# A change to a kernel

A Trainium2 kernel in raw Bass. Each change is traced through the code before it is run; then its result is given, and at the end why.

## The inputs

From the reference program:

~~~python
kernel_name = 'mk_hybrid_d1_jaxref_r8_f259c6'
~~~

The reference program's inputs, by name, type and shape:

~~~text
L0_attn_a_x: float32 [16, 256, 128]
L0_attn_a_head_dim_mask: int32 [128]
L0_attn_a_w_q: float32 [128, 128]
L0_attn_a_w_k: float32 [128, 128]
L0_attn_a_w_v: float32 [128, 128]
L0_attn_a_w_o: float32 [128, 128]
L0_attn_b_attn_W: float32 [128, 384]
L0_attn_b_attn_b: float32 [384]
L0_attn_b_out_W: float32 [128, 128]
L0_attn_b_out_b: float32 [128]
L0_ffn_router_w: float32 [128, 8]
L0_ffn_w1: float32 [8, 128, 512]
L0_ffn_b1: float32 [8, 512]
L0_ffn_w2: float32 [8, 512, 128]
L0_ffn_b2: float32 [8, 128]
L0_ffn_sw1: float32 [128, 512]
L0_ffn_sb1: float32 [512]
L0_ffn_sw2: float32 [512, 128]
L0_ffn_sb2: float32 [128]
~~~

## The kernel

This version passes the check below. Parts that the changes do not touch are left out, as marked.

~~~python
import math
from contextlib import ExitStack
import concourse.bass as bass
from concourse import mybir
ALU = mybir.AluOpType
ACT = mybir.ActivationFunctionType
AX = mybir.AxisListType
F32 = mybir.dt.float32
BF16 = mybir.dt.bfloat16
F32R = mybir.dt.float32r
I32 = mybir.dt.int32
U32 = mybir.dt.uint32
P = 128
SEQS, SEQ, D = 16, 256, 128
T = SEQS * SEQ
NT = T // P
PAIRS = SEQS // 2
E, F = 8, 512
FT = F // P
CAP = min(max(4, math.ceil(2 * 1.25 * T / E)), T)
CH = 2
CHUNKS = CAP // P // CH
NCH = E * CHUNKS
PIECES = T // (CH * P)
FRONT = (10, 10)
ITEMS = PIECES + NCH
SLOT_TILES = E * CHUNKS * CH
RING = 5
ROWS = 10
# ... lines 30 to 35 stand in the diff
TINY = 1.1920928955078125e-07
STEP, SPAN = 27, 5
QUERY_EXP, KEY_EXP = 52, -61
SHARED_SCALE = 0.1
HEADS, HD = 16, 8
GRP = HEADS // 4
LAYERS = 2
WB_LOADS = 11
QUAD = 4 * P
LEAD, SECOND, PLACED = 5, 8, 5
LIMITS, GATES = 7, 14
START = 4
BY_SP = 7
def need(eng, sem, value):
    if value > 0:
        eng.wait_ge(sem, value)
def piece_of(l, w):
    if w < FRONT[l]:
        return w
    return w - NCH if w >= FRONT[l] + NCH else None
def item_of_chunk(l, c):
    return ITEMS * l + FRONT[l] + c
def item_of_piece(l, p):
    return ITEMS * l + (p if p < FRONT[l] else p + NCH)
def valid(pair):
    return 0 <= pair < PAIRS
def shifted_group(i, h, g, by):
    q = GRP * h + g + by
    return i + q // (2 * GRP), q // GRP % 2, q % GRP
class Signals:
    pass
def build(nc, x_in, hd_mask, w_q, w_k, w_v, w_o, attn_W, attn_b, out_W, out_b, router_w,
          w1, b1, w2, b2, sw1, sb1, sw2, sb2, out):
    with ExitStack() as ctx:
        def sb(name, shape, dt=F32):
            return ctx.enter_context(nc.sbuf_tensor(name, shape, dt))
        def sem(name):
            return ctx.enter_context(nc.semaphore(name))
        x_slots = nc.dram_tensor("x_slots", [E * CAP, XR], F32).ap()
        y_rows = nc.dram_tensor("y_rows", [2 * T, D], F32).ap()
        qk_rows = nc.dram_tensor("qk_rows", [2, P, 2, 2, SEQ], F32).ap()
        mask_rows = nc.dram_tensor("mask_rows", [32, P], F32).ap()
        bank = [ctx.enter_context(nc.psum_tensor(f"bank{k}", [P, 512], F32)) for k in range(8)]
        ident = sb("ident", [P, P])
        before = sb("before", [P, P], BF16)
        ones_bf = sb("ones_bf", [P, P], BF16)
        rev = sb("rev", [P, E])
        neg_half = sb("neg_half", [P, 4])
        base_row = sb("base_row", [P, 32], BF16)
        first_slot = sb("first_slot", [P, E]); end_slot = sb("end_slot", [P, E])
        slot_id = sb("slot_id", [P, SLOT_TILES])
        wq = sb("wq", [P, D]); wk = sb("wk", [P, D]); wv = sb("wv", [P, D]); wo = sb("wo", [P, D])
        mask_i = sb("mask_i", [P, 1], I32); mask_f = sb("mask_f", [P, 1])
        wT = sb("wT", [P, 3, D])
        wo_m = sb("wo_m", [P, D])
        m_qk = sb("m_qk", [P, D])
        m_vo = sb("m_vo", [P, D])
        router = sb("router", [P, E])
        sw1_s = sb("sw1_s", [P, F]); sw2_s = sb("sw2_s", [P, FT, D])
        bias_rows = sb("bias_rows", [38, P]); bias_T = sb("bias_T", [P, 38])
        b2_b = sb("b2_b", [P, E, D]); sb2_b = sb("sb2_b", [P, D])
        x = sb("x", [P, NT, D])
        xnT_all = sb("xnT_all", [P, T])
        xr = sb("xr", [P, NT, XR])
# ... lines 100 to 102 left out
        xn = sb("xn", [P, 4, D])
        xnT = sb("xnT", [P, 2, SEQ]); v_s = sb("v_s", [P, 2, 2, D])
# ... lines 105 to 114 left out
        with ExitStack() as shared_place:
            y_all = shared_place.enter_context(nc.sbuf_tensor("y_all", [P, 2, NT, D], F32))
        bdk = sb("bdk", [P, 2, GRP, 4, SEQ], F32R)
        with ExitStack() as shared_place:
            xg_all = shared_place.enter_context(nc.sbuf_tensor("xg_all", [P, RING * CH * XR], F32))
            yo = shared_place.enter_context(nc.sbuf_tensor("yo", [P, RING, CH, D], F32))
        xg = xg_all[:, 0:RING * CH * D].rearrange("p (r i e) -> p r i e", r=RING, e=BLK)
        x_id = xg_all[:, RING * CH * D:].rearrange("p (r j k) -> p r j k", r=RING, j=CH)
# ... lines 123 to 131 left out
        on = sb("on", [P, 2, HEADS, HD]); onT = sb("onT", [P, SEQ]); osum = sb("osum", [P, 2, HEADS])
        x_cols = sb("x_cols", [P, 2, CH * P])
        xT_hl = sb("xT_hl", [P, 2, 2, CH * P], F32R)
        sw1_hl = sb("sw1_hl", [P, 2, F], F32R)
        w1_hl = [sb(f"w1_hl{k}", [P, 2, F], F32R) for k in range(2)]
        hT = sb("hT", [P, 2, FT, CH * P])
        w1_s = [sb(f"w1_s{k}", [P, F]) for k in range(2)]
        w2_s = [sb(f"w2_s{k}", [P, FT, D]) for k in range(2)]
        row_cur = sb("row_cur", [P, ROWS, CH], U32)
        yab = sb("yab", [P, 2, 4, D])
        v_ext = sb("v_ext", [P, 2, 2, HEADS, 32])
        negp = sb("negp", [P, 2, P])
        qkv_w = sb("qkv_w", [P, HEADS, 3, HD]); w3 = sb("w3", [P, 3, HEADS, HD]); ow = sb("ow", [P, D])
        bv_b = sb("bv_b", [P, HEADS, HD]); ob_b = sb("ob_b", [P, D]); bq_s = sb("bq_s", [P, 1])
        S = Signals()
        S.const_pool = sem("const_pool")
        S.const_dve = sem("const_dve")
        S.x_head = sem("x_head")
        S.x_second = sem("x_second")
        S.x_tail = sem("x_tail")
        S.w_in = sem("w_in")
        S.wqkv_in = sem("wqkv_in")
        S.w_moe_in = sem("w_moe_in")
        S.bias_in = sem("bias_in")
        S.bias_tr = sem("bias_tr")
        S.bias_set = sem("bias_set")
        S.w_tr = sem("w_tr")
        S.w_trs = sem("w_trs")
        S.wfold_mm = sem("wfold_mm")
        S.wfold = sem("wfold")
        S.zero_set = sem("zero_set")
        S.slots_zeroed = sem("slots_zeroed")
        S.rows_zeroed = sem("rows_zeroed")
        S.bdk_zeroed = sem("bdk_zeroed")
        S.key_mask = sem("key_mask")
        S.key_mask_in = sem("key_mask_in")
        S.query_mask = sem("query_mask")
        S.query_mask_out = sem("query_mask_out")
        S.ln_stats = sem("ln_stats")
        S.ln_mv = sem("ln_mv")
        S.ln_ve = sem("ln_ve")
        S.ln_rstd = sem("ln_rstd")
        S.xn_ready = sem("xn_ready")
        S.xn_tr = sem("xn_tr")
        S.xnT_ready = sem("xnT_ready")
        S.gv_done = sem("gv_done")
        S.gT_ready = sem("gT_ready")
        S.v_ready = sem("v_ready")
        S.scores_done = sem("scores_done")
        S.max_ready = sem("max_ready")
        S.probs_ready = sem("probs_ready")
        S.probs_tr = sem("probs_tr")
        S.pT_ready = sem("pT_ready")
        S.y_done = sem("y_done")
        S.rsum_ready = sem("rsum_ready")
        S.attn_added = sem("attn_added")
        S.ln2_stats = sem("ln2_stats")
        S.ln2_mv = sem("ln2_mv")
        S.ln2_ve = sem("ln2_ve")
        S.ln2_rstd = sem("ln2_rstd")
        S.ln_nb = sem("ln_nb")
        S.ln2_nb = sem("ln2_nb")
        S.ln_nm = sem("ln_nm")
        S.ln2_nm = sem("ln2_nm")
        S.xn2_ready = sem("xn2_ready")
        S.xn2_tr = sem("xn2_tr")
        S.xn2T_ready = sem("xn2T_ready")
        S.logits_done = sem("logits_done")
        S.lead = sem("lead")
        S.exped = sem("exped")
        S.second = sem("second")
        S.counts_done = sem("counts_done")
        S.placed = sem("placed")
        S.limits = sem("limits")
        S.gated = sem("gated")
        S.slots1 = sem("slots1")
        S.slots2_even = sem("slots2_even")
        S.slots2_odd = sem("slots2_odd")
        S.xg_used = sem("xg_used")
        S.row_set = sem("row_set")
        S.xT_hi = sem("xT_hi")
        S.xT_ready = sem("xT_ready")
        S.w1_hi = sem("w1_hi")
        S.sw1_split = sem("sw1_split")
        S.w1_split = sem("w1_split")
        S.bias_added = sem("bias_added")
        S.h_done = sem("h_done")
        S.h_ready = sem("h_ready")
        S.yo_done = sem("yo_done")
        S.yo_ready = sem("yo_ready")
        S.w1_in0 = sem("w1_in0")
        S.w1_in1 = sem("w1_in1")
        S.y_in0 = sem("y_in0")
        S.y_in1 = sem("y_in1")
        S.comb = sem("comb")
        S.y_used = sem("y_used")
        S.tail_scaled = sem("tail_scaled")
        S.diag_set = sem("diag_set")
        S.tail_mm = sem("tail_mm")
        S.tail_half_dve = sem("tail_half_dve")
        S.tail_dve = sem("tail_dve")
        S.stored = sem("stored")
        S.wb_in = sem("wb_in")
        S.init_b = sem("init_b")
        S.tb_done = sem("tb_done")
        S.tb_ready = sem("tb_ready")
        S.qk_done = sem("qk_done")
        S.qk32_ready = sem("qk32_ready")
        S.vb_done = sem("vb_done")
        S.vb_ready = sem("vb_ready")
        S.hilo_hi = sem("hilo_hi")
        S.hilo_done = sem("hilo_done")
        S.qks_stored0 = sem("qks_stored0")
        S.qks_stored1 = sem("qks_stored1")
        S.bdk_in0 = sem("bdk_in0")
        S.bdk_in1 = sem("bdk_in1")
        S.qc_in0 = sem("qc_in0")
        S.qc_in1 = sem("qc_in1")
        S.a_done = sem("a_done")
        S.amax_done = sem("amax_done")
        S.negT_done = sem("negT_done")
        S.neg_set = sem("neg_set")
        S.c_done = sem("c_done")
        S.exp_done = sem("exp_done")
        S.aff_done = sem("aff_done")
        S.pv_done = sem("pv_done")
        S.ot_ready = sem("ot_ready")
        S.otr_done = sem("otr_done")
        S.osum_ready = sem("osum_ready")
        S.on_ready = sem("on_ready")
        S.onT_done = sem("onT_done")
        S.onT_ready = sem("onT_ready")
        S.pr_done = sem("pr_done")
        S.xb_added = sem("xb_added")
        S.ob_added = sem("ob_added")
        S.v_set = sem("v_set")
        gat = [sem(f"loaded{k}") for k in range(RING)]
        sca = [sem(f"scattered{k}") for k in range(RING)]
        y_back = [sem(f"y_back{k}") for k in range(PAIRS)]
        slots2 = (S.slots2_even, S.slots2_odd)
# ... lines 272 to 277 left out
        diag_places = (v_ext[:, :, :, :, :].rearrange("p a k (h i) r -> p (a k h) (i r)", i=4),
                       oT[:, :, :].rearrange("p g (j q) -> p (g j) q", q=P))
        def diag(k):
            return diag_places[k // 16][:, k % 16, :]
        pe_bank = {6: bank[5], 7: bank[4]}
        def quad_pieces(l, q):
            return max(item_of_piece(l, 2 * q), item_of_piece(l, 2 * q + 1)) + 1
        def yb(w, l):
            if w < 4:
                return bank[(4, 6)[w % 2]]
            return bank[7 - w % 2]
        def counted(bk):
            return bk[:, 256:384].rearrange("p (t k e) -> p t k e", t=4, k=2)
        @block.sync
        def _(sp):
            sp.dma_start(x[:, 0:4, :], x_rows[:, 0:4, :]).then_inc(S.x_head, 16)
            sp.dma_start(x[:, 4:8, :], x_rows[:, 4:8, :]).then_inc(S.x_second, 16)
            sp.wait_ge(S.wqkv_in, 16 * 3)
            sp.wait_ge(S.w_in, 16 * 2)
            sp.dma_start(x[:, 8:NT, :], x_rows[:, 8:NT, :]).then_inc(S.x_tail, 16)
            sp.wait_ge(S.zero_set, 1)
            zeros = xg_all[:, :]
            sp.dma_start(x_slots.rearrange("(p a r) d -> p a (r d)", p=P, a=8), zeros.unsqueeze(1).broadcast_to([P, 8, RING * CH * XR])
                         ).then_inc(S.slots_zeroed, 16)
            sp.dma_start(sw1_s[:, :], sw1).then_inc(S.w_moe_in, 16)
            sp.dma_start(sw2_s[:, :, :], sw2.rearrange("(f p) d -> p f d", p=P)).then_inc(S.w_moe_in, 16)
            sp.dma_start(b2_b[:, :, :], b2.unsqueeze(0).broadcast_to([P, E, D])).then_inc(S.w_moe_in, 16)
            sp.dma_start(sb2_b[:, :], sb2.unsqueeze(0).broadcast_to([P, D])).then_inc(S.w_moe_in, 16)
            sp.dma_start(qkv_w[:, :, :, :].rearrange("p h c d -> p (h c d)"), attn_W).then_inc(S.wb_in, 16)
            for gg in range(2):
                for j in range(4):
                    sp.dma_start(ow[64 * gg + 16 * j:64 * gg + 16 * j + 16, :],
                                 out_W.rearrange("(a b j d) n -> a j b d n", a=2, b=2, j=4)[gg, j]).then_inc(S.wb_in, 16)
            sp.dma_start(ob_b[:, :], out_b.unsqueeze(0).broadcast_to([P, D])).then_inc(S.wb_in, 16)
            sp.dma_start(bv_b[:, :, :], attn_b.rearrange("(h c d) -> c h d", c=3, d=HD)[2:3].broadcast_to([P, HEADS, HD])
                         ).then_inc(S.wb_in, 16)
            def weights(ge):
                h, e = ge % 2, ge % E
                sm = (S.w1_in0, S.w1_in1)[h]
                if ge >= 2:
                    l, last = (ge - 2) // E, CHUNKS * ((ge - 2) % E) + CHUNKS - 1
                    sp.wait_ge(S.yo_done, item_of_chunk(l, last) + 1)
                    sp.wait_ge(S.w1_split, ge - 1)
                sp.dma_start(w1_s[h][:, :], w1[e:e + 1, :, :].rearrange("a p f -> p (a f)")).then_inc(sm, 16)
                sp.dma_start(w2_s[h][:, :, :], w2[e:e + 1, :, :].rearrange("a (f p) d -> p (a f) d", p=P)).then_inc(sm, 16)
            def load(l, c):
                g = NCH * l + c
                need(sp, S.xg_used, g - RING + 1)
# ... lines 326 to 332 stand in the diff
                sp.wait_ge(S.slots1, 512 * (l + 1))
                sp.wait_ge(S.slots2_even, 256 * (l + 1))
                sp.wait_ge(S.slots2_odd, 256 * (l + 1))
                for c in range(RING):
                    load(l, c)
                for c in range(NCH):
                    if c + RING < NCH:
                        load(l, c + RING)
                    if c % CHUNKS == 1 and CHUNKS < c < NCH - CHUNKS:
                        weights(E * l + c // CHUNKS + 1)
            def rows_back(l):
                for r in range(RING):
                    sp.wait_ge(sca[r], 32 * (NCH // RING) * (l + 1))
            y_in = (S.y_in0, S.y_in1)
            def y_load(p, c):
                need(sp, (S.comb, S.y_used)[c], p)
                rows = y_rows[c * T + QUAD * p:c * T + QUAD * (p + 1), :].rearrange("(q t) d -> q t d", q=P)
                sp.dma_start(yab[:, c, :, :], rows).then_inc(y_in[c], 16)
            def restack(t, par):
                n = 2 * t + par
                rows_stored, k_in, q_in = ((S.qks_stored0, S.bdk_in0, S.qc_in0), (S.qks_stored1, S.bdk_in1, S.qc_in1))[par]
                sp.wait_ge(S.hilo_done, n + 1)
                need(sp, k_in, 16 * 12 * t)
                need(sp, q_in, 64 * t)
                sp.dma_start(qk_rows[par], qks[:, par, :, :, :].bitcast(F32)).then_inc(rows_stored, 16)
                need(sp, S.c_done, 3 * GRP * (n - 1))
                sp.dma_start(qc[96:P, par, :, :].bitcast(F32).rearrange("p g (a q) -> p (g a) q", a=2), mask_rows.unsqueeze(1).broadcast_to([32, 2 * GRP, P])).then_inc(q_in, 16)
                sp.wait_ge(rows_stored, 16 * t + 16)
                rows = qk_rows[par].rearrange("(g r) a b t -> r g a b t", g=GRP)
                for part, half in enumerate((0, 1, 0)):
                    for j in range(4):
                        if n == 0 and 4 * part + j >= BY_SP:
                            continue
                        r = HD * j
                        sp.dma_start(bdk[32 * part + r:32 * part + r + HD, par, :, j, :].bitcast(F32), rows[r:r + HD, :, half, 1, :]
                                     ).then_inc(k_in, 16)
                if n == 0:
                    return
                for part, half in enumerate((0, 0, 1)):
                    sp.dma_start(qc[32 * part:32 * part + 32, par, :, :].bitcast(F32), rows[:, :, half, 0, :]).then_inc(q_in, 16)
            def attn_b_pair(i):
                for h in range(2):
                    if valid(i + 3):
                        y_load(i + 3, h)
                    if valid(i + 1):
                        restack(i + 1, h)
            weights(0)
            weights(1)
            sp.dma_start(y_rows.rearrange("(p a r) d -> p a (r d)", p=P, a=8), zeros[:, 0:8 * D].unsqueeze(1).broadcast_to([P, 8, 8 * D])
                         ).then_inc(S.rows_zeroed, 16)
            sp.wait_ge(S.rows_zeroed, 16)
            sp.dma_start(bdk[0:96, :, :, :, :].bitcast(F32).rearrange("p a g j t -> p (a g j t)"),
                         y_rows.rearrange("(p r) d -> p (r d)", p=P)[0:96]).then_inc(S.bdk_zeroed, 16)
            sp.wait_ge(S.bdk_zeroed, 16)
            sp.wait_ge(S.key_mask, KEY_MASK_STEPS)
            src = bdk[96:P, 0, 0, :, :].bitcast(F32).rearrange("p j t -> p (j t)").unsqueeze(1)
            for par in range(2):
                sp.dma_start(bdk[96:P, par, 1 - par:GRP, :, :].bitcast(F32).rearrange("p g j t -> p g (j t)"),
                             src.broadcast_to([32, GRP - 1 + par, 4 * SEQ])).then_inc(S.key_mask_in, 16)
            sp.wait_ge(S.query_mask, SPAN + 1)
            sp.dma_start(mask_rows, qc[96:P, 0, 0, 0:P].bitcast(F32)).then_inc(S.query_mask_out, 16)
            sp.wait_ge(S.query_mask_out, 16)
            sp.wait_ge(S.slots_zeroed, 16)
            chunk_loads(0)
            weights(E)
            weights(E + 1)
            rows_back(0)
            for p in range(2):
                for c in range(2):
                    y_load(p, c)
            for i in range(-1, PAIRS + 1):
                attn_b_pair(i)
            chunk_loads(1)
            rows_back(1)
            for q in range(PAIRS):
                for c in range(2):
                    rows = y_rows[c * T + QUAD * q:c * T + QUAD * (q + 1), :].rearrange("(p t) d -> p t d", p=P)
                    sp.dma_start(y_all[:, c, 4 * q:4 * q + 4, :], rows).then_inc(y_back[q], 16)
            for q in range(PAIRS):
                sp.wait_ge(S.tail_dve, q + 1)
                sp.dma_start(out_rows[:, 4 * q:4 * q + 4, :], x[:, 4 * q:4 * q + 4, :]).then_inc(S.stored, 16)
            sp.wait_ge(S.stored, 16 * PAIRS)
# ... lines 415 to 420 stand in the diff
                return ins.then_inc(S.const_pool, 1)
            const(pool.memset(ident[:, :], 0.0))
            const(pool.memset(before[:, :], 1.0))
            const(pool.memset(base_row[:, :], 0.0))
            const(pool.memset(neg_half[:, :], -0.5))
            pool.wait_ge(S.const_pool, 4)
            const(pool.affine_select(out=ident[:, :], in_=ident[:, :], compare_op=ALU.not_equal, fill=1.0,
                                     base=0, pattern=[[-1, P]], channel_multiplier=1))
            const(pool.affine_select(out=before[:, :], in_=before[:, :], compare_op=ALU.is_gt, fill=0.0,
                                     base=0, pattern=[[1, P]], channel_multiplier=-1))
            const(pool.memset(ones_bf[:, :], 1.0))
            const(pool.iota(rev[:, :], [[-1, E]], base=E, channel_multiplier=0, allow_small_or_imprecise_dtypes=True))
            const(pool.memset(base_row[0:2, 0:E], 1.0))
            pool.wait_ge(S.const_pool, 9)
            const(pool.iota(base_row[0:1, 0:E], [[-CAP, E]], base=-CAP, channel_multiplier=0, allow_small_or_imprecise_dtypes=True))
            const(pool.iota(base_row[0:1, E:2 * E], [[CAP, E]], base=0, channel_multiplier=0, allow_small_or_imprecise_dtypes=True))
            const(pool.iota(first_slot[:, :], [[CAP, E]], base=0, channel_multiplier=0, allow_small_or_imprecise_dtypes=True))
            const(pool.iota(end_slot[:, :], [[CAP, E]], base=CAP, channel_multiplier=0, allow_small_or_imprecise_dtypes=True))
            const(pool.iota(slot_id[:, :], [[CH * P, NCH], [P, CH]], base=0, channel_multiplier=1, allow_small_or_imprecise_dtypes=True))
            const(pool.iota(xr[:, :, D].rearrange("p (q j) -> p q j", j=4), [[QUAD, PAIRS], [1, 4]], base=0, channel_multiplier=4,
                            allow_small_or_imprecise_dtypes=True))
            const(pool.memset(xr[:, :, D + 1:XR], 0.0))
            assert n_const == N_CONST_POOL, n_const
            def key_masks():
                rows = bdk[96:P, 0, 0, 0, 0:P]
                pool.memset(rows.bitcast(F32), -2.0 ** (KEY_EXP + STEP * SPAN)).then_inc(S.key_mask, 1)
                for m in range(SPAN, 0, -1):
                    pool.wait_ge(S.key_mask, SPAN - m + 1)
                    pool.affine_select(out=rows, in_=rows, compare_op=ALU.is_ge, pattern=[[1, P]], channel_multiplier=-SPAN,
                                       base=4 * SPAN - m, fill=-2.0 ** (KEY_EXP + STEP * (m - 1)) if m > 1 else 0.0).then_inc(S.key_mask, 1)
                pool.wait_ge(S.key_mask, SPAN + 1)
                pool.affine_select(out=rows, in_=rows, compare_op=ALU.is_ge, pattern=[[0, P]], channel_multiplier=1,
                                   base=-4, fill=0.0).then_inc(S.key_mask, 1)
                pool.wait_ge(S.key_mask, SPAN + 2)
                pool.tensor_copy(bdk[96:P, 0, 0, 0, P:SEQ], rows).then_inc(S.key_mask, 1)
                pool.wait_ge(S.key_mask, SPAN + 3)
                pool.tensor_copy(bdk[96:P, 0, 0, 1:4, :], bdk[96:P, 0, 0, 0:1, :].broadcast_to([32, 3, SEQ])).then_inc(S.key_mask, 1)
                pool.wait_ge(S.key_mask, SPAN + 4)
            def key_ones():
                for j in range(4):
                    pool.affine_select(out=bdk[96:P, 0, 0, j, :], in_=bdk[96:P, 0, 0, j, :], compare_op=ALU.not_equal,
                                       pattern=[[0, SEQ]], channel_multiplier=1, base=-j, fill=1.0).then_inc(S.key_mask, 1)
                    pool.wait_ge(S.key_mask, SPAN + 5 + j)
            def query_masks():
                rows = qc[96:P, 0, 0, 0:P]
                pool.memset(rows.bitcast(F32), 0.0).then_inc(S.query_mask, 1)
                for l in range(SPAN):
                    pool.wait_ge(S.query_mask, l + 1)
                    pool.affine_select(out=rows, in_=rows, compare_op=ALU.not_equal, pattern=[[1, P]], channel_multiplier=-SPAN,
                                       base=4 * SPAN - l, fill=2.0 ** (QUERY_EXP - STEP * l)).then_inc(S.query_mask, 1)
                pool.wait_ge(S.query_mask, SPAN + 1)
            def rstd_of(q, n):
                pool.wait_ge(S.ln_mv, n)
                pool.tensor_scalar(ve[:, 4 * q:4 * q + 4], mv[:, 4 * q:4 * q + 4, 1], EPS, 1.0, ALU.add, ALU.mult).then_inc(S.ln_ve, 1)
                pool.wait_ge(S.ln_ve, n)
                pool.tensor_tensor(rstd[:, 4 * q:4 * q + 4], ve[:, 4 * q:4 * q + 4], neg_half[:, :], ALU.pow).then_inc(S.ln_rstd, 1)
            def shift_of(i):
                if i > 1:
                    pool.wait_ge(S.xn_ready, PAIRS + i)
                pool.tensor_scalar(nm[:, :], mv[:, 4 * i:4 * i + 4, 0], -1.0, 1.0, ALU.mult, ALU.mult).then_inc(S.ln_nm, 1)
                pool.wait_ge(S.ln_nm, i)
                pool.wait_ge(S.ln_rstd, PAIRS + i + 1)
                pool.tensor_tensor(nb[:, :], nm[:, :], rstd[:, 4 * i:4 * i + 4], ALU.mult).then_inc(S.ln_nb, 1)
            def shift2_of(i):
                need(pool, S.xn2_ready, PAIRS + i)
                pool.tensor_scalar(nm2[:, :], mv2[:, :, 0], -1.0, 1.0, ALU.mult, ALU.mult).then_inc(S.ln2_nm, 1)
                pool.wait_ge(S.ln2_nm, i + 1)
                pool.wait_ge(S.ln2_rstd, PAIRS + i + 1)
                pool.tensor_tensor(nb2[:, :], nm2[:, :], rstd2[:, :], ALU.mult).then_inc(S.ln2_nb, 1)
            def rstd2_of(n):
                pool.wait_ge(S.ln2_mv, n)
                if n > PAIRS + 1:
                    pool.wait_ge(S.xn2_ready, n - 1)
                pool.tensor_scalar(ve2[:, :], mv2[:, :, 1], EPS, 1.0, ALU.add, ALU.mult).then_inc(S.ln2_ve, 1)
                pool.wait_ge(S.ln2_ve, n)
                pool.tensor_tensor(rstd2[:, :], ve2[:, :], neg_half[:, :], ALU.pow).then_inc(S.ln2_rstd, 1)
            def dispatch(l, k):
                q, c, j = k // 8, k % 8 // 4, k % 4
                n, t = PAIRS * l + q, 4 * q + j
                if k % 4 == 0:
                    if c == 0:
                        pool.wait_ge(S.placed, PLACED * (n + 1))
                    elif n > 0:
                        pool.wait_ge(slots2[(n - 1) % 2], 64 * ((n - 1) // 2 + 1))
                if k == 0:
                    if l == 0:
                        pool.wait_ge(S.slots_zeroed, 16)
# ... lines 508 to 514 stand in the diff
                pool.wait_ge(S.yo_ready, item_of_chunk(l, c) + 1)
                pool.wait_ge(S.row_set, g + 1)
                if c == 0:
                    if l == 0:
                        pool.wait_ge(S.bdk_zeroed, 16)
                    else:
# ... lines 521 to 527 stand in the diff
                pool.wait_ge(S.const_pool, N_CONST_POOL)
                pool.wait_ge(S.ln_rstd, 1)
                key_masks()
                rstd_of(1, 2)
                pool.wait_ge(S.ln_rstd, 2)
                key_ones()
                query_masks()
                for q in range(2, 7):
                    rstd_of(q, q + 1)
                rstd2_of(1)
                rstd_of(7, 8)
                rstd2_of(2)
                k = 0
                def row():
                    nonlocal k
                    dispatch(0, k)
                    k += 1
                for i in range(2, PAIRS):
                    n = 2 * i
                    if i > 2:
                        pool.wait_ge(S.probs_tr, n + 1)
                        row()
                        pool.wait_ge(S.gv_done, min(n + 3, SEQS))
                        row()
                    pool.wait_ge(S.y_done, n + 1)
                    row()
                    pool.wait_ge(S.probs_tr, n + 2)
                    row()
                    pool.wait_ge(S.gv_done, min(n + 4, SEQS))
                    row()
                    pool.wait_ge(S.y_done, n + 2)
                    row()
                    if i > 2:
                        row()
                    rstd2_of(i + 1)
                for k in range(k, 2 * NT):
                    dispatch(0, k)
            def attn_b_consts():
                pool.wait_ge(S.wb_in, 16 * WB_LOADS)
                for c in range(3):
                    pool.tensor_copy(w3[:, c, :, :], qkv_w[:, :, c, :])
                pool.memset(negp[:, :, :], 0.0)
                pool.memset(v_ext[:, :, :, :, 0:HD], 0.0)
                pool.memset(v_ext[:, :, :, :, HD + 1:16 + HD], 0.0)
                pool.memset(v_ext[:, :, :, :, 16 + HD + 1:32], 0.0)
                by_group = v_ext[:, :, :, :, :].rearrange("p a k (c b j) r -> p (a k c) b (j r)", c=2, b=2)
                for b in range(2):
                    for at in range(2):
                        col = by_group[:, :, b, :].rearrange("p c (j r) -> p c j r", r=32)[:, :, :, 16 * at + HD:16 * at + HD + 1]
# ... lines 577 to 587 left out
            def add_ob(i):
                pool.wait_ge(S.xn_ready, PAIRS + i + 1)
                xs = x[:, 4 * i:4 * i + 4, :]
                pool.tensor_tensor(xs, xs, ob_b[:, :].unsqueeze(1).broadcast_to([P, 4, D]), ALU.add).then_inc(S.ob_added, 1)
# ... lines 592 to 613 left out
            for c in range(NCH):
# ... lines 615 to 627 left out
            for c in range(NCH):
                scatter(1, c)
        @block.tensor
        def _(pe):
# ... lines 632 to 689 left out
            def r_transpose(n):
# ... lines 691 to 695 left out
                for j in range(4):
                    m = pe.transpose(R_[:, j * P:(j + 1) * P], xr[:, t + j, 0:D], ident[:, :])
# ... lines 698 to 756 left out
            def first_mm(l, w):
# ... lines 758 to 761 left out
                else:
                    ge, c = E * l + (w - FRONT[l]) // CHUNKS, w - FRONT[l]
                    wt = w1_hl[ge % 2]
                    if c % CHUNKS == 0:
                        pe.wait_ge(S.w1_split, ge + 1)
# ... lines 767 to 784 left out
            def second_mm(l, w):
# ... lines 786 to 789 left out
                else:
                    wt = w2_s[(E * l + (w - FRONT[l]) // CHUNKS) % 2]
# ... lines 792 to 799 left out
                for j in range(CH):
# ... lines 801 to 804 left out
            def moe(l, start, upto):
                last = PAIRS * (l + 1) - 1
                for w in range(start, upto):
                    c = w - FRONT[l]
# ... lines 809 to 1032 left out
        def _(act):
# ... lines 1034 to 1044 left out
            act.activation(m_qk[:, :], bank[2][:, 0:P], ACT.Copy, scale=float(D) ** -0.5)
# ... lines 1046 to 1070 left out
                act.activation(pT[:, :, :].rearrange("p a k -> p (a k)"), PT_[:, :], ACT.Copy).then_inc(S.pT_ready, 1)
            def r_copy(n):
                act.wait_ge(S.xn2_tr, n + 1)
                t = 4 * (n % PAIRS)
                act.activation(xnT_all[:, t * P:(t + 4) * P], R_[:, :], ACT.Copy).then_inc(S.xn2T_ready, 1)
            def gate_exps(n):
                q = n % PAIRS
                act.wait_ge(S.lead, LEAD * n + 2)
                act.activation(G[:, 4 * q:4 * q + 4, :], S_[:, :, :], ACT.Exp).then_inc(S.exped, 1)
            def attn_a_pair(i):
                n = 2 * i
                if valid(i):
                    p_copy(n)
                if 0 <= n + 2 < SEQS:
                    g_copy(n + 2)
                if 0 <= n + 1 < SEQS:
                    exps(n + 1)
                if 0 <= n + 2 < SEQS:
                    v_copy(n + 2)
                if 0 <= n + 3 < SEQS:
                    xnT_copy(n + 3)
                if valid(i):
                    p_copy(n + 1)
                if valid(i - 1):
                    r_copy(i - 1)
                if 0 <= n + 3 < SEQS:
                    g_copy(n + 3)
                if 0 <= n + 2 < SEQS:
                    exps(n + 2)
                if valid(i - 1):
                    gate_exps(i - 1)
                if 0 <= n + 3 < SEQS:
                    v_copy(n + 3)
                if 0 <= n + 4 < SEQS:
                    xnT_copy(n + 4)
            for i in range(-2, PAIRS):
                attn_a_pair(i)
                if i == -1:
                    act.wait_ge(S.bias_tr, 1)
                    act.activation(bias_T[:, :], R_[:, 0:38], ACT.Copy).then_inc(S.bias_set, 1)
            act.activation(bq_s[:, :], bias_T[:, 36:37], ACT.Copy, scale=HD ** -0.5)
            HB = bank[0:4]
            def silus(l, w):
                n, p = ITEMS * l + w, piece_of(l, w)
                b0 = E * FT if p is not None else FT * ((w - FRONT[l]) // CHUNKS)
                act.wait_ge(S.h_done, n + 1)
                need(act, S.yo_done, n - 1)
                for f in range(FT):
# ... lines 1119 to 1127 stand in the diff
                    elif l == 0 and w == 1:
                        gate_exps(last)
                    c = w - FRONT[l] - 24
                    if l == 1 and 0 <= c < 8:
                        for k in range(2 * c, 2 * c + 2):
                            diagonal(k)
                    if l == 1 and w in TAIL_SCALE:
                        for q in TAIL_SCALE[w]:
                            scale_tail(q)
            def diagonal(k):
                t = 4 * BY_PE + k // 2
                act.wait_ge(S.gated, GATES * LAYERS)
                act.activation(diag(k), ident[:, :], ACT.Copy, scale=gate[:, k % 2, t:t + 1]).then_inc(S.diag_set, 1)
            def scale_tail(q):
                act.wait_ge(y_back[q], 32)
                act.wait_ge(S.gated, GATES * LAYERS)
                for t in range(4 * q, 4 * q + 4):
                    a = act.activation(y_all[:, 1, t, :], y_all[:, 1, t, :], ACT.Copy, scale=gate[:, 1, t:t + 1])
                a.then_inc(S.tail_scaled, 1)
            AB, CB, OB, MB, XB, ZB = bank[0:2], bank[2:4], bank[4], bank[5], bank[6], bank[7]
            def o_copy(t, par):
                n = 2 * t + par
                act.wait_ge(S.pv_done, GRP * (n + 1))
                need(act, S.otr_done, n)
                act.activation(oT[:, 0:2, :].rearrange("p g t -> p (g t)"), OB[:, :], ACT.Copy).then_inc(S.ot_ready, 1)
            def on_copy(t, par):
                n = 2 * t + par
                act.wait_ge(S.onT_done, n + 1)
                need(act, S.pr_done, n)
                act.activation(onT[:, :], XB[:, 0:SEQ], ACT.Copy).then_inc(S.onT_ready, 1)
            def first_rows():
                rows = qk_rows[0].rearrange("(g r) a b t -> r g a b t", g=GRP)
                act.wait_ge(S.qks_stored0, 16)
                for k in range(BY_SP, 12):
                    part, j = divmod(k, 4)
                    act.dma_start(bdk[32 * part + HD * j:32 * part + HD * j + HD, 0, :, j, :].bitcast(F32),
                                  rows[HD * j:HD * j + HD, :, part % 2, 1, :]).then_inc(S.bdk_in0, 16)
                for part in range(3):
                    act.dma_start(qc[32 * part:32 * part + 32, 0, :, :].bitcast(F32), rows[:, :, part // 2, 0, :]).then_inc(S.qc_in0, 16)
            def bt_copy(t, par):
                n = 2 * t + par
                act.wait_ge(S.tb_done, n + 1)
                need(act, S.vb_done, n - 1)
                act.activation(xnT[:, par, :], ZB[:, 0:SEQ], ACT.Copy).then_inc(S.tb_ready, 1)
            def qk_bias(t, par):
                n = 2 * t + par
                act.wait_ge(S.qk_done, n + 1)
                need(act, S.hilo_done, n)
# ... lines 1176 to 1203 left out
            def norms_r(q):
                if q == 0:
                    act.wait_ge(S.slots1, 512)
                    act.wait_ge(S.slots2_even, 256)
                    act.wait_ge(S.slots2_odd, 256)
                act.wait_ge(S.ln2_nb, q + 1)
                for j in range(4):
                    a = act.activation(xr[:, 4 * q + j, 0:D], x[:, 4 * q + j, :], ACT.Identity, bias=nb2[:, j:j + 1],
# ... lines 1212 to 1269 left out
        def _(dve):
# ... lines 1271 to 1301 left out
            def norm_r(n, j):
                t = 4 * (n % PAIRS) + j
                if j == 0:
                    if n == PAIRS:
                        dve.wait_ge(S.slots1, 512)
                        dve.wait_ge(S.slots2_even, 256)
                        dve.wait_ge(S.slots2_odd, 256)
                    dve.wait_ge(S.ln2_rstd, n + 1)
                a = dve.tensor_scalar(xr[:, t, 0:D], x[:, t, :], mv2[:, j, 0:1], rstd2[:, j:j + 1], ALU.subtract, ALU.mult)
# ... lines 1311 to 1362 left out
            def placed(n, k, bk):
# ... lines 1364 to 1374 left out
                elif k == 2:
                    dve.tensor_scalar(far[:, :, :], rr[:, :, 2:4], float(CAP), FAR, ALU.is_ge, ALU.mult).then_inc(S.placed, 1)
# ... lines 1377 to 1381 left out
            def limits(l, k):
# ... lines 1383 to 1385 left out
                if k == 0:
                    dve.wait_ge(S.counts_done, PAIRS * (l + 1))
                    dve.scalar_tensor_tensor(out=lim1[:, :], in0=bank[5][:, 384 + E:384 + 2 * E], scalar=float(CAP), in1=first_slot[:, :],
# ... lines 1389 to 1403 left out
                else:
                    dve.wait_ge(S.limits, done)
                    if l == 1:
                        dve.wait_ge(S.row_set, NCH)
                    dve.scalar_tensor_tensor(out=row_add[:, :], in0=ge1[:, :], scalar=T + OUT, in1=ge2[:, :],
                                             op0=ALU.mult, op1=ALU.add).then_inc(S.limits, 1)
            def gates(l, k):
# ... lines 1411 to 1430 left out
                elif k == 7:
                    dve.scalar_tensor_tensor(out=gk[:, 0, :], in0=RR[:, :, 3], scalar=float(CAP), in1=gk[:, 0, :], op0=ALU.is_lt, op1=ALU.mult)
# ... lines 1433 to 1467 left out
            def x_split(l, w):
                n, p = ITEMS * l + w, piece_of(l, w)
                need(dve, S.h_done, n - 1)
                if p is not None:
                    dve.wait_ge(S.xn2T_ready, PAIRS * l + p // 2 + 1)
                    src = xnT_all[:, CH * P * p:CH * P * (p + 1)]
                else:
                    c = w - FRONT[l]
                    g = NCH * l + c
                    dve.wait_ge(gat[g % RING], 16 * CHUNK_LOADS * (g // RING + 1))
                    dve.transpose(x_cols[:, c % 2, :], xg[:, g % RING, :, :].rearrange("p i e -> p (i e)")).then_inc(S.xg_used, 1)
                    dve.wait_ge(S.xg_used, g + 1)
# ... lines 1480 to 1563 left out
            def bias_add(l, q):
                xs = x[:, 4 * q:4 * q + 4, :]
                dve.scalar_tensor_tensor(out=xs, in0=sb2_b[:, :].unsqueeze(1).broadcast_to([P, 4, D]),
                                         scalar=SHARED_SCALE, in1=xs, op0=ALU.mult, op1=ALU.add).then_inc(S.bias_added, 1)
            def w1_split(ge):
                h = ge % 2
                dve.wait_ge((S.w1_in0, S.w1_in1)[h], 32 * (ge // 2 + 1))
                if ge >= 2:
                    l, last = (ge - 2) // E, CHUNKS * ((ge - 2) % E) + CHUNKS - 1
                    dve.wait_ge(S.h_done, item_of_chunk(l, last) + 1)
                dve.tensor_copy(w1_hl[h][:, 0, :], w1_s[h][:, :]).then_inc(S.w1_hi, 1)
                dve.wait_ge(S.w1_hi, ge + 1)
                dve.tensor_tensor(w1_hl[h][:, 1, :], w1_s[h][:, :], w1_hl[h][:, 0, :].bitcast(F32), ALU.subtract
                                  ).then_inc(S.w1_split, 1)
            def rows_of(l, c):
                g = NCH * l + c
                dve.wait_ge(gat[g % RING], 16 * CHUNK_LOADS * (g // RING + 1))
                if c == 0:
                    dve.wait_ge(S.limits, LIMITS * (l + 1))
                need(dve, sca[g % RING], 32 * ((g - ROWS) // RING + 1))
                dve.tensor_tensor(row_cur[:, g % ROWS, :], x_id[:, g % RING, :, 0], row_add[:, CH * c:CH * c + CH], ALU.add
                                  ).then_inc(S.row_set, 1)
            def y_copy(l, w):
                n, p = ITEMS * l + w, piece_of(l, w)
                rows = yb(w, l)[:, 0:CH * P].rearrange("p (a d) -> p a d", a=CH)
                dve.wait_ge(S.yo_done, n + 1)
                if p is not None:
                    dve.wait_ge(S.bias_added, PAIRS * l + p // 2 + 1)
                    xs = x[:, CH * p:CH * p + CH, :]
                    dve.scalar_tensor_tensor(out=xs, in0=rows, scalar=SHARED_SCALE, in1=xs, op0=ALU.mult, op1=ALU.add
                                             ).then_inc(S.yo_ready, 1)
                    return
                c = w - FRONT[l]
                g = NCH * l + c
                need(dve, sca[g % RING], 32 * (g // RING))
                e = c // CHUNKS
                dve.tensor_tensor(yo[:, g % RING, :, :], rows, b2_b[:, e:e + 1, :].broadcast_to([P, CH, D]), ALU.add
                                  ).then_inc(S.yo_ready, 1)
            def moe(l, start, upto):
                last = PAIRS * (l + 1) - 1
                for w in range(start, upto):
                    c = w - FRONT[l]
                    if l == 0 and w == 0:
                        for j in range(4):
                            norm_r(last, j)
                    if c == -1:
                        y_copy(l, w - 1)
                    if w + 1 < ITEMS and not (l == 0 and w == 0):
                        x_split(l, w + 1)
                        if 0 <= c + 1 < NCH:
                            rows_of(l, c + 1)
                    if l == 0 and w == 1:
                        for k in range(PLACED):
                            placed(last - 1, k, bank[5])
                        for k in range(LEAD):
                            lead(last, k)
                    elif l == 0 and w == 2:
                        for k in range(SECOND):
                            second(last, k)
                    elif l == 0 and w == 3:
                        for k in range(PLACED):
                            placed(last, k, bank[5])
                    if l == 1 and w == ITEMS - 2:
                        tail_half(0)
                        tail_half(1)
                    if l == 0 and w == ITEMS - 3:
# ... lines 1630 to 1635 stand in the diff
                        tail_add(0)
                        tail_half(2)
                    if l == 1 and w == ITEMS - 1:
                        tail_add(1)
                        tail_half(3)
                        tail_add(2)
                        tail_half(4)
                        tail_add(3)
                    if w < FRONT[l] and w % 2 == 0:
                        bias_add(l, w // 2)
                    if w == (4, 5)[l]:
                        for k in range(LIMITS):
                            limits(l, k)
                    elif w == (5, 6)[l]:
# ... lines 1650 to 1657 stand in the diff
                        for j in range(4):
                            norm_b(0, j)
            def tail_half(q):
                dve.wait_ge(y_back[q], 32)
                dve.wait_ge(S.yo_ready, quad_pieces(1, q))
                for t in range(4 * q, 4 * q + 4):
                    a = dve.scalar_tensor_tensor(out=x[:, t, :], in0=y_all[:, 0, t, :], scalar=gate[:, 0, t:t + 1],
                                                 in1=x[:, t, :], op0=ALU.mult, op1=ALU.add)
                a.then_inc(S.tail_half_dve, 1)
            def tail_add(q):
                xs = x[:, 4 * q:4 * q + 4, :]
                if q < BY_PE:
                    dve.wait_ge(S.tail_half_dve, q + 1)
                    dve.wait_ge(S.tail_scaled, q + 1)
                    other = y_all[:, 1, 4 * q:4 * q + 4, :]
                else:
                    dve.wait_ge(S.yo_ready, ITEMS * LAYERS)
                    dve.wait_ge(S.tail_mm, q - BY_PE + 1)
                    other = pe_bank[q][:, :].rearrange("p (t d) -> p t d", t=4)
                dve.tensor_tensor(xs, xs, other, ALU.add).then_inc(S.tail_dve, 1)
            y_in = (S.y_in0, S.y_in1)
            def combine(q, c):
                dve.wait_ge(y_in[c], 16 * (q + 1))
                if c == 0:
                    dve.wait_ge(S.yo_ready, quad_pieces(0, q))
                else:
                    dve.wait_ge(S.comb, q + 1)
                for j in range(4):
                    t = 4 * q + j
                    a = dve.scalar_tensor_tensor(out=x[:, t, :], in0=yab[:, c, j, :], scalar=gate[:, c, t:t + 1],
                                                 in1=x[:, t, :], op0=ALU.mult, op1=ALU.add)
                a.then_inc((S.comb, S.y_used)[c], 1)
            AB, CB, OB, MB, XB, ZB = bank[0:2], bank[2:4], bank[4], bank[5], bank[6], bank[7]
            def max_b(t, par, g, k):
                U = 2 * GRP * t + GRP * par + g
                if k == 0:
                    need(dve, S.negT_done, U - 1)
                dve.wait_ge(S.a_done, 3 * U + k + 1)
                heads, first = (4, 0) if k == 0 else (2, 2 * k - 2)
                c0 = 64 if k else 96
                dst = negp[:, g % 2, c0 + first:c0 + first + heads]
                dve.tensor_reduce(dst, AB[(g + k) % 2][:, :].rearrange("p (j k) -> p j k", j=heads), AX.X, ALU.max,
                                  negate=True).then_inc(S.amax_done, 1)
            def split(t, par):
                n = 2 * t + par
                dve.wait_ge(S.qk32_ready, n + 1)
                need(dve, (S.qks_stored0, S.qks_stored1)[par], 16 * t)
                dve.tensor_copy(qks[:, par, 0, :, :], qk32[:, :, :]).then_inc(S.hilo_hi, 1)
# ... lines 1706 to 1708 left out
            def v_bias(t, par):
# ... lines 1710 to 1712 left out
                dve.tensor_tensor(v_s[:, par, :, :], ZB[:, 0:SEQ].rearrange("p (k d) -> p k d", k=2),
                                  bv_b[:, :, :].rearrange("p h d -> p (h d)").unsqueeze(1).broadcast_to([P, 2, D]),
# ... lines 1715 to 1853 left out
def kernel(**inputs):
# ... lines 1855 to 1863 left out
    out = nc.dram_tensor("out_x", (SEQS, SEQ, D), F32, kind="ExternalOutput").ap()
# ... lines 1865 to 1867 left out
~~~

## The check

Each version is built for the chip and then run in the instruction-level simulator with its race detector on. The run must end, and the outputs must be finite and agree with the reference within bounds. A version can fail by a data race, a semaphore race, a deadlock, NaN or inf, wrong values, a read of memory that it has not written, or a refusal by the build. The simulator fills memory that was never written with NaN and refuses most reads of bytes that still belong to an earlier tile.

## Change 1, to the kernel above

~~~diff
--- before.py
+++ after.py
@@ -30,6 +30,7 @@
 XR = 136
 BLK = 32
 CHUNK_LOADS = D // BLK + 1
+BY_SP_FIRST = 2
 FAR = 65536.0
 OUT = 4.0 * T
 EPS = 1e-5
@@ -326,7 +327,7 @@
                 need(sp, S.row_set, g - RING + 1)
                 rows = x_slots[CH * P * c:CH * P * (c + 1), :]
                 by_block = rows.rearrange("(i r) d -> r i d", r=BLK)
-                for b in range(D // BLK):
+                for b in range(BY_SP_FIRST if c == 0 else D // BLK):
                     sp.dma_start(xg[BLK * b:BLK * b + BLK, g % RING, :, :], by_block[:, :, BLK * b:BLK * b + BLK]).then_inc(gat[g % RING], 16)
                 sp.dma_start(x_id[:, g % RING, :, :], rows[:, D:XR].rearrange("(j p) k -> p j k", j=CH)).then_inc(gat[g % RING], 16)
             def chunk_loads(l):
@@ -415,6 +416,7 @@
         @block.gpsimd
         def _(pool):
             n_const = 0
+            last_slot, last_row = pool.to_reg(E * CAP - 1), pool.to_reg(2 * T - 1)
             def const(ins):
                 nonlocal n_const
                 n_const += 1
@@ -508,7 +510,7 @@
                     else:
                         pool.wait_ge(S.xg_used, NCH)
                 pool.indirect_dma_start(x_slots, bass.IndirectOffsetOnAxis(ap=slot_u[:, c, t:t + 1], axis=0),
-                                        xr[:, t, :], None, bounds_check=E * CAP - 1, oob_is_err=False
+                                        xr[:, t, :], None, bounds_check=last_slot, oob_is_err=False
                                         ).then_inc(S.slots1 if c else slots2[n % 2], 16)
             def scatter(l, c):
                 g = NCH * l + c
@@ -521,7 +523,7 @@
                         pool.wait_ge(S.y_used, PAIRS)
                 for j in range(CH):
                     pool.indirect_dma_start(y_rows, bass.IndirectOffsetOnAxis(ap=row_cur[:, g % ROWS, j:j + 1], axis=0),
-                                            yo[:, g % RING, j, :], None, bounds_check=2 * T - 1, oob_is_err=False
+                                            yo[:, g % RING, j, :], None, bounds_check=last_row, oob_is_err=False
                                             ).then_inc(sca[g % RING], 16)
             def attn_a():
                 rstd_of(0, 1)
@@ -1119,9 +1121,20 @@
                     a = act.activation(hT[:, w % 2, f, :], HB[2 * (w % 2) + f // 2][:, (f % 2) * 256:(f % 2) * 256 + 256],
                                        ACT.Silu, bias=bias_T[:, b0 + f:b0 + f + 1])
                 a.then_inc(S.h_ready, 1)
+            def first_chunk(l):
+                act.wait_ge(S.slots1, 512 * (l + 1))
+                act.wait_ge(S.slots2_even, 256 * (l + 1))
+                act.wait_ge(S.slots2_odd, 256 * (l + 1))
+                need(act, S.xg_used, NCH * l - RING + 1)
+                by_block = x_slots[0:CH * P, :].rearrange("(i r) d -> r i d", r=BLK)
+                g = NCH * l
+                for b in range(BY_SP_FIRST, D // BLK):
+                    act.dma_start(xg[BLK * b:BLK * b + BLK, g % RING, :, :], by_block[:, :, BLK * b:BLK * b + BLK]).then_inc(gat[g % RING], 16)
             def moe(l, start, upto):
                 last = PAIRS * (l + 1) - 1
                 for w in range(start, upto):
+                    if w == FRONT[l]:
+                        first_chunk(l)
                     silus(l, w)
                     if l == 0 and w == 0:
                         r_copy(last)
@@ -1630,6 +1643,8 @@
                         combine(0, 0)
                         combine(0, 1)
                         stats_b(0)
+                    if c % CHUNKS == 3 and 0 <= c < NCH - CHUNKS:
+                        w1_split(E * l + c // CHUNKS + 1)
                     if w > 0 and c != -1:
                         y_copy(l, w - 1)
                     if l == 1 and w == ITEMS - 2:
@@ -1650,8 +1665,6 @@
                         w1_split(E * l)
                     if c in (21, 26, 31) and 5 + (c - 21) // 5 >= (FRONT[l] + 1) // 2:
                         bias_add(l, 5 + (c - 21) // 5)
-                    if c % CHUNKS == 3 and 0 <= c < NCH - CHUNKS:
-                        w1_split(E * l + c // CHUNKS + 1)
                     if 5 <= c < 5 + GATES:
                         gates(l, c - 5)
                     if l == 0 and w == ITEMS - 2:
~~~

### Trace

1. Hunks in order.
   - `BY_SP_FIRST = 2` is a new constant.
   - SP `load` now sends blocks 0 and 1 of chunk 0 plus `x_id`. The other chunks keep 4 blocks.
   - Pool makes the registers `last_slot` and `last_row`.
   - `dispatch` and `scatter` pass those registers as `bounds_check`.
   - ACT gains `first_chunk`, called at `w == FRONT[l]`. It loads blocks 2 and 3 of chunk 0 into `xg` partitions 64:128 and increments `gat[g % RING]`.
   - DVE's in-loop `w1_split` moves ahead of `y_copy(l, w - 1)`.

2. Sizes. CAP = 1280, CHUNKS = 5, NCH = 40, PIECES = 16, ITEMS = 56, E = 8. `xg_all` has 5*2*136 = 1360 columns. `xg` is columns 0:1280, and slot 0 is columns 0:256, viewed as 8 blocks of 32.

3. Count on `gat[0]`. `CHUNK_LOADS` = 128/32 + 1 = 5. For g = 0, SP gives 2 + 1 and ACT gives 2, each by 16, so 80. DVE waits `16 * CHUNK_LOADS * (0 + 1)` = 80. For g = 40 the total is 720, and DVE waits 80*9 = 720. For g = 5, SP alone gives 5 loads. Partitions 0:64 come from SP and 64:128 from ACT, so all 128 are covered. `by_block[:, :, 64:96]` is [32, 8, 32], the same shape as its destination. The counts agree.

4. Can ACT block the thing it waits for? DVE at w = 9 runs `y_copy(l, 8)`, since c = -1, then `x_split(l, 10)`, which waits for all five loads. ACT reaches `first_chunk` after `silus(l, 9)`, which needs `h_done` for item 9 and `yo_done` for item 7. Item 9's split was done by DVE at w = 8, and `y_copy(l, 8)` precedes the blocked split. ACT work after `silus(l, 10)` could never have been needed earlier, because that call waits for the product of `x_split(l, 10)`. In layer 0, `slots1` 512 needs `placed(last, k, ...)` from DVE at w = 3. No cycle appears.

5. Slot reuse in layer 1. g = 40 takes slot 0, last used by g = 35. ACT's `need` asks `xg_used` >= 40 - 5 + 1 = 36, which the transpose of g = 35 provides. ACT does not wait for `row_set` 36, unlike SP. Is `gat[0]` then raised beside `rows_of(0, 35)`, which waits for 640? ACT has passed `silus(1, 9)`, whose `h_done` depends on DVE splits issued after all of DVE's layer 0 waits. That orders it. ACT leaves `x_id` alone.

6. `x_slots` contents. ACT waits `slots1` 512*(l+1) and both `slots2` at 256*(l+1). That is 32 DMAs * 16 and 16 * 16 per parity, the full counts. The Trainium skill's DMA page says the full increment means the data has landed. Layer 1 dispatch overwrites `x_slots` after `xg_used` reaches NCH, and that follows the `gat` waits covering ACT's reads. Ordered.

7. Who else touches `xg` slot 0 before the first load? SP has `zeros = xg_all[:, :]`. Two DMAs read it: the `x_slots` zeroing, signalling `S.slots_zeroed`, and the `y_rows` zeroing from `zeros[:, 0:8 * D]`, signalling `S.rows_zeroed`. The second reads columns 0:1024 on all 128 partitions. Slot 0, columns 0:256, partitions 64:128, lies inside both.

8. First reader against ACT's write. `dispatch` at k == 0, l == 0 has `pool.wait_ge(S.slots_zeroed, 16)`, and ACT waits for the dispatch semaphores. Closed by that chain.

9. Second reader. SP's own loads follow `sp.wait_ge(S.rows_zeroed, 16)` in program order; the two blocks moved to ACT lose that wait. Does another chain reach ACT? After that wait SP produces `bdk_zeroed`, `key_mask_in`, `query_mask_out`, then the chunk loads. `weights(0)` and `weights(1)` are issued before the zeroing, so `w1_split(0)` carries no order. Pool's printed `bdk_zeroed` wait is in `scatter` at c == 0, after every layer 0 dispatch. `key_masks` and `query_masks` wait only on their own semaphores.

10. Following ACT itself: items 0..9 in layer 0 are pieces, needing `xn2T_ready`, `w_moe_in` data and `h_done`. The `sw1` and `sw2` DMAs precede the `y_rows` zeroing. DVE waits for SP's part of `gat[0]` at w = 9, but ACT does not wait for anything DVE does after it. Sharing the DMA engines gives no order: the Trainium skill says nothing orders DMAs across engines, and only the completion semaphore does. No printed line orders the `rows_zeroed` read before ACT's write. Parts of ACT (1034 to 1070) and PE are left out; no unseen wait is assumed.

11. In time the zeroing starts early and the ACT load comes after all of the first attention, so values would very likely be right. It is a missing order, visible to a detector that follows semaphores.

12. The moved `w1_split`. c = 3 gives ge = 1, whose weights are issued early. c = 8 gives ge = 2, at w = 18. It waits `h_done` 15 (chunk 4, item 14), already passed by the `need` of `x_split(l, 19)`. Its weights come at SP c = 6, after `yo_done` 15 and `w1_split` 1, and `load(l, 11)` there needs `xg_used` 7 and `row_set` 7. None of these needs `y_copy(l, 17)`. The last, c = 33, gives ge = 7 from SP c = 31 with load 36, `xg_used` 32. Layer 1 shifts by 8. No cycle.

13. Bounds registers hold 8*1280 - 1 = 10239 and 8191, the old limits, and are created on the engine that uses them. The Trainium skill does not say whether the builder takes a register here; nothing printed rewrites them.

14. Weighing. Counts, slot reuse, dispatch order and the split move hold. The one open place is ACT's layer 0 write into `xg[64:128, 0]` against the `y_rows` zeroing DMA that reads the same bytes, with `S.rows_zeroed` awaited only by SP. The forecast is a data race there. The doubt is an order hidden in omitted lines, or a detector that sees only accesses overlapping in time.

Verdict before the run: it fails with a data race (chance of passing: 36 in 100).

### Result

The version failed with a data race.

~~~text
RaceCondition: Single-core race (core 0)
WRITE(xg_all) without proper synchronization with prior op READ(xg_all) that updates rows_zeroed to 16, but this WRITE only waited on rows_zeroed >= 0. Both are SDMA packets (numbered per (queue, engine) ring, over the whole run, in the order their producers registered them): prior is packets on HWDGE queue of SP (qSPDynamicHW) engines 0,1,2,3,4,5,6,7,8,9,10,11,12,13,14,15 (#22 on engine 0); current is packets on HWDGE queue of Activation (qActDynamicHW) engines 0,1,2,3,4,5,6,7,8,9,10,11,12,13,14,15 (#10 on engine 0): different DMA queues, and nothing but a waited semaphore orders packets acro [cut]
Prior Instruction I-78 :  SP DMACopy out=[dt.float32@y_rows_set:[[1024, 1024], [1, 1], [1, 1024]]] in=[dt.float32@xg_all_set:[[1360, 128], [0, 8], [1, 1024]]] queue=qSPDynamicHW mode=Copy oob_is_err=True cce_op=AluOpType.bypass single_packet=False ant_dge_precooked=False  update:S[rows_zeroed]+=16
Current Instruction I-8687 : ACT DMACopy wait:S[slots2_odd]>=256 out=[dt.float32@xg_all_set+87040:[[1360, 32], [32, 8], [1, 32]]] in=[dt.float32@x_slots_set+64:[[136, 32], [4352, 8], [1, 32]]] queue=qActDynamicHW mode=Copy oob_is_err=True cce_op=AluOpType.bypass single_packet=False ant_dge_precooked=True  update:S[loaded0]+=16
~~~

## Trying a fix

Step 9 found it: I-78, SP's `y_rows` zeroing, reads `xg_all` columns 0:1024 and raises `rows_zeroed` to 16. I-8687, ACT's `first_chunk` block 2 at offset 87040 = 64 * 1360, writes slot 0 having waited for 0. The message is cut after the queues.

~~~diff
--- before.py
+++ after.py
@@ -1123,4 +1123,5 @@
                 a.then_inc(S.h_ready, 1)
             def first_chunk(l):
+                act.wait_ge(S.rows_zeroed, 16)
                 act.wait_ge(S.slots1, 512 * (l + 1))
                 act.wait_ge(S.slots2_even, 256 * (l + 1))
~~~

One wait before both ACT loads orders them after the last zeroing read. The only printed increment of `rows_zeroed` is 16, raised before SP's chunk loads and needing nothing from item 9, so neither layer should block. The counts on `gat[0]` stay 80 and 720. What remains is a second fault hidden by the first, likely in tensors of the omitted lines that share the place of `xg_all` in layer 1. Chance of passing: 85 in 100.

The patched version passed the check.

The pass confirms that the missing wait on `S.rows_zeroed` was the fault and that no other which the check sees hid behind it; the patched version was not run on a chip. The patch cures it and keeps the change whole. In layer 1 the wait is already met; in layer 0 it adds no need to the use of chunk 0, because DVE's wait for 80 on `gat[0]` already needs SP's loads, which follow SP's own wait on `S.rows_zeroed`. A wait on Pool beside `pool.wait_ge(S.slots_zeroed, 16)` would reach ACT through the dispatch semaphores, but it would also hold the layer 0 dispatch, and it was not run.

## Why change 1 failed

The rule is in the message and in the Trainium skill's DMA page: nothing orders DMAs across engines except a waited completion semaphore. Before the change all four blocks were issued by SP after its own `sp.wait_ge(S.rows_zeroed, 16)`. The missing order is real on a chip too, though the zeroing is issued very early; whether wrong values would ever appear was not run.

The trace in hindsight. The forecast was right. Step 9 decided it: "the two blocks moved to ACT lose that wait", with step 7 naming the reader and step 10 finding no other chain to ACT. Recounted: 80 and 720 on `gat[0]`, `xg_used` 36 and `h_done` 15 all hold. Step 10 left a doubt about left-out ACT and PE lines; the message settles it, since ACT had waited only for `rows_zeroed >= 0`. Step 11's "values would very likely be right" is an estimate, not run. The register bounds of step 13 were built, which settles that the builder takes them. The moved `w1_split` and the count on `gat` stand in the patched version too.

To carry over. When a DMA moves to another issuing engine, list every wait that preceded it in the old engine's program, one-time set-up waits included, and for each order that the DMA still needs find a wait on the new engine or a chain of waits that reaches it, as step 5 does for `row_set`. A buffer that also served as a source of zeros has readers as well as earlier writers to order against.
